# A change to a kernel

A Trainium2 kernel in Tile for eight cores. Each change is traced through the code before it is run; then its result is given, and at the end why.

## The inputs

From the reference program:

~~~python
kernel_name = 'mk_xattn_seq_d1_seqx_r2_3674f1'
~~~

The reference program's inputs, by name, type and shape, before any split over the cores:

~~~text
x: bfloat16 [16, 256, 2048]
ctx_4096: bfloat16 [16, 256, 2048]
mask_Bx1x4096_ff1: bfloat16 [16, 1, 2048]
L0_xattn_W_in: bfloat16 [768, 256]
L0_xattn_b_in: bfloat16 [768]
L0_xattn_W_out: bfloat16 [256, 256]
L0_xattn_b_out: bfloat16 [256]
~~~

## The kernel

This version passes the check below.

~~~python
import numpy as np
import concourse.bass as bass
import concourse.tile as tile
from concourse import libnrt, mybir
BF = mybir.dt.bfloat16
F32 = mybir.dt.float32
ACTF = mybir.ActivationFunctionType
ALU = mybir.AluOpType
PSUM = bass.MemoryType.PSUM
POOL, SP = mybir.EngineType.Pool, mybir.EngineType.SP
STEPS = 8
TOK = 512
C = 256
SCALE = 1.0 / float(np.sqrt(32.0))
EPS = 1e-5
def input_shard_spec():
    act = ("core_a", None, ("core_b", "hbm"))
    return {"x": act, "ctx_4096": act, "mask_Bx1x4096_ff1": act}
def _routes():
    arms = [libnrt.ArmIdentity(k, n=128) for k in range(128)]
    return {a.logical: a.pa for a in arms}
def kernel(tc, ins, outs):
    nc = tc.nc
    x, ctx, msk = ins["x"], ins["ctx_4096"], ins["mask_Bx1x4096_ff1"]
    w_in, b_in = ins["L0_xattn_W_in"], ins["L0_xattn_b_in"]
    w_out, b_out = ins["L0_xattn_W_out"], ins["L0_xattn_b_out"]
    out = outs[0]
    pa_of = _routes()
    eye = np.eye(128, dtype=np.float32)
    sel = np.zeros((8, 32, 4), np.float32)
    for r in range(8):
        for q in range(4):
            for s in range(4):
                sel[r, (r // 4 * 4 + q) * 4 + s, s] = 1.0 / 2048.0
    eye_d = nc.inline_tensor(eye, name="eye_const")
    sel_d = nc.inline_tensor(sel, name="sel_const")
    from contextlib import ExitStack
    with ExitStack() as es:
        def pool(name, bufs, **k):
            return es.enter_context(tc.tile_pool(name=name, bufs=bufs, **k))
        cst = pool("cst", 1)
        big = pool("big", 1)
        wk = pool("wk", 2)
        ps_s = pool("ps_s", 1, space=PSUM)
        ps_u = pool("ps_u", 1, space=PSUM)
        ps_p = pool("ps_p", 2, space=PSUM)
        ra = [big.tile([128, 2, 4, TOK], BF, name=f"ra{p}") for p in range(STEPS)]
        rb = [big.tile([128, 2, 4, TOK], BF, name=f"rb{p}") for p in range(STEPS)]
        gat = [cst.tile([32, 128], F32, name=f"gat{p}") for p in range(STEPS)]
        cc = es.enter_context(tc.collective(
            replica_groups=[list(range(8))],
            shared_outs=[t[:] for t in ra] + [t[:] for t in rb] + [t[:] for t in gat],
            sems=2 * STEPS,
        ))
        es.enter_context(tc.manual_schedule(engines={mybir.EngineType.PE, mybir.EngineType.Activation, mybir.EngineType.DVE, POOL, SP}))
        win = cst.tile([128, 6, C], BF, name="win")
        wout = cst.tile([128, 2, C], BF, name="wout")
        idf = cst.tile([128, 128], F32, name="idf")
        bt = cst.tile([8, 128], BF, name="bt")
        mrow = cst.tile([32, 128], BF, name="mrow")
        mqr = cst.tile([32, 2, 64], BF, name="mqr")
        mb = cst.tile([128, STEPS, TOK], BF, name="mb")
        selt = cst.tile([32, 4], F32, name="selt")
        ctall = big.tile([128, STEPS, 2, TOK], BF, name="ctall")
        xall = big.tile([128, STEPS, 2, TOK], BF, name="xall")
        ct = [ctall[:, p] for p in range(STEPS)]
        xt = [xall[:, p] for p in range(STEPS)]
        def load(eng, dst, src, p):
            eng.dma_start(out=dst[p], in_=src[p].rearrange("(k p) t -> p k t", p=128))
        mq_src = msk.rearrange("b o (jj jp c q) -> c (b o jj) jp q", jj=2, jp=2, c=2, q=64)
        nc.sync.dma_start(out=win[:, 0:4], in_=w_in[0:512].rearrange("(m p) c -> p m c", p=128))
        nc.scalar.dma_start(out=idf[:], in_=eye_d[:, :])
        load(nc.sync, ct, ctx, 0)
        nc.scalar.dma_start(out=win[:, 4:6], in_=w_in[512:768].rearrange("(m p) c -> p m c", p=128))
        nc.sync.dma_start(out=bt[0:6, :], in_=b_in.rearrange("(m p) -> m p", p=128))
        nc.sync.dma_start(out=bt[6:8, :], in_=b_out.rearrange("(m p) -> m p", p=128))
        nc.sync.dma_start(out=mrow[:], in_=msk.rearrange("b o (j t) -> (b o j) t", t=128))
        for c2 in range(2):
            nc.sync.dma_start(out=mqr[c2 * 16:(c2 + 1) * 16], in_=mq_src[c2])
        nc.sync.dma_start(out=wout[:], in_=w_out.rearrange("(m p) c -> p m c", p=128))
        pid = nc.sync.partition_id()
        load(nc.sync, ct, ctx, 1)
        nc.sync.dma_start(out=mb[:, 0:2], in_=msk[0:2].rearrange("b o t -> o b t").broadcast_to([128, 2, TOK]))
        load(nc.sync, xt, x, 0)
        load(nc.sync, ct, ctx, 2)
        load(nc.sync, xt, x, 1)
        nc.sync.dma_start(out=selt[:], in_=sel_d[bass.ds(pid, 1)].rearrange("o r s -> (o r) s"))
        load(nc.sync, ct, ctx, 3)
        load(nc.sync, xt, x, 2)
        nc.sync.dma_start(out=mb[:, 2:8], in_=msk[2:8].rearrange("b o t -> o b t").broadcast_to([128, 6, TOK]))
        for p in range(4, STEPS):
            load(nc.sync, ct, ctx, p)
            load(nc.sync, xt, x, p - 1)
        load(nc.sync, xt, x, STEPS - 1)
        idb = cst.tile([128, 128], BF, name="idb")
        nc.vector.tensor_copy(idb[:], idf[:])
        mh = cst.tile([128, 2], F32, name="mh")
        nc.gpsimd.memset(mh[:], -0.5)
        wT = cst.tile([128, 2, 768], BF, name="wT")
        woT = cst.tile([128, 2, C], BF, name="woT")
        for g in range(2):
            for kt in range(2):
                n = 4 if g == 0 else 2
                t = ps_p.tile([128, 2, 512], BF, name="tw", tag="p")
                for m in range(n):
                    nc.tensor.transpose(t[:, 0, m * 128:(m + 1) * 128], win[:, g * 4 + m, kt * 128:(kt + 1) * 128], idb[:])
                eng = nc.vector.tensor_copy if kt == 0 else nc.scalar.copy
                eng(wT[:, kt, g * 512:g * 512 + n * 128], t[:, 0, 0:n * 128])
        bcol_ps = ps_p.tile([128, 8], BF, name="bcolp", tag="p")
        nc.tensor.transpose(bcol_ps[:], bt[:], idb[0:8, 0:8])
        bcol = cst.tile([128, 8], F32, name="bcol")
        bvb = cst.tile([128, 2], BF, name="bvb")
        nc.vector.tensor_copy(bcol[:], bcol_ps[:])
        nc.vector.tensor_copy(bvb[:], bcol_ps[:, 4:6])
        m01 = cst.tile([32, 2, 64], F32, name="m01")
        anyk = cst.tile([32, 2], F32, name="anyk")
        meff = cst.tile([32, 2, 64], BF, name="meff")
        mk = cst.tile([128, STEPS, 4], F32, name="mk")
        mq = cst.tile([128, 2, STEPS, 2], F32, name="mq")
        b2 = cst.tile([128, 2], F32, name="b2")
        def masks():
            nc.vector.tensor_scalar(out=m01[:], in0=mrow[:].rearrange("r (c k) -> r c k", c=2), scalar1=0.0, scalar2=None, op0=ALU.is_gt)
            nc.vector.tensor_reduce(out=anyk[:], in_=m01[:], axis=mybir.AxisListType.X, op=ALU.max)
            nc.vector.tensor_scalar(out=anyk[:], in0=anyk[:], scalar1=-1.0, scalar2=1.0, op0=ALU.mult, op1=ALU.add)
            nc.vector.tensor_tensor(out=meff[:], in0=m01[:], in1=anyk[:].unsqueeze(2).broadcast_to([32, 2, 64]), op=ALU.max)
            mk_ps = ps_p.tile([128, 64], BF, name="mkp", tag="p")
            nc.tensor.transpose(mk_ps[:, 0:32], meff[:].rearrange("r c k -> r (c k)"), idb[0:32, 0:32])
            nc.tensor.transpose(mk_ps[:, 32:64], mqr[:].rearrange("r c k -> r (c k)"), idb[0:32, 0:32])
            nc.vector.tensor_copy(mk[:].rearrange("p a b -> p (a b)"), mk_ps[:, 0:32])
            nc.vector.tensor_copy(mq[:].rearrange("p a b c -> p (a b c)"), mk_ps[:, 32:64])
        def outweights():
            t = ps_p.tile([128, 2, 512], BF, name="two", tag="p")
            for kt in range(2):
                for m in range(2):
                    nc.tensor.transpose(t[:, kt, m * 128:(m + 1) * 128], wout[:, m, kt * 128:(kt + 1) * 128], idb[:])
            nc.vector.tensor_copy(woT[:], t[:, :, 0:C])
            b2_ps = ps_p.tile([128, 2], F32, name="b2p", tag="p")
            for m in range(2):
                for kt in range(2):
                    nc.tensor.matmul(b2_ps[:, m:m + 1], woT[:, kt, m * 128:(m + 1) * 128], bvb[:, kt:kt + 1],
                                     start=(kt == 0), stop=(kt == 1), skip_group_check=True)
            nc.vector.tensor_add(b2[:], b2_ps[:], bcol[:, 6:8])
        Q, K, V, A, ST, MV, VAR, RS = ({} for _ in range(8))
        def residual(p):
            bm = wk.tile([128, 2, TOK], BF, name="bm", bufs=1)
            for h in range(2):
                nc.vector.tensor_scalar(out=bm[:, h], in0=mb[:, p], scalar1=b2[:, h:h + 1], scalar2=None, op0=ALU.mult)
                nc.gpsimd.tensor_tensor(out=xt[p][:, h], in0=bm[:, h], in1=xt[p][:, h], op=ALU.add)
        def vones(p):
            V[p] = wk.tile([128, 4, 8, 33], BF, name="v")
            nc.gpsimd.tensor_copy(V[p][:, :, :, 32:33], mk[:, p].unsqueeze(2).unsqueeze(3).broadcast_to([128, 4, 8, 1]))
        def qk(p):
            Q[p] = wk.tile([128, 2, TOK], BF, name="q", bufs=1)
            K[p] = wk.tile([128, 2, TOK], BF, name="k", bufs=1)
            for i, m in enumerate((0, 2, 1, 3)):
                ps = ps_s.tile([128, TOK], F32, name=f"qk{i}", tag=f"s{i}")
                for kt in range(2):
                    nc.tensor.matmul(ps[:], wT[:, kt, m * 128:(m + 1) * 128], ct[p][:, kt], start=(kt == 0), stop=(kt == 1))
                if m < 2:
                    nc.vector.tensor_scalar(out=Q[p][:, m], in0=ps[:], scalar1=bcol[:, m:m + 1], scalar2=None, op0=ALU.add)
                else:
                    nc.vector.tensor_copy(K[p][:, m - 2], ps[:])
        def vproj(p, jj):
            ps = ps_p.tile([128, 2, C], F32, name="vp", tag="p")
            for jp in range(2):
                j = jj * 2 + jp
                for kt in range(2):
                    nc.tensor.matmul(ps[:, jp], ct[p][:, kt, j * 128:(j + 1) * 128], wT[:, kt, 512:768], start=(kt == 0), stop=(kt == 1), skip_group_check=True)
            for jp in range(2):
                j = jj * 2 + jp
                nc.scalar.activation(V[p][:, j, :, 0:32], ps[:, jp].rearrange("p (h d) -> p h d", h=8), ACTF.Copy, scale=mk[:, p, j:j + 1])
        def scores(p):
            s = [ps_s.tile([128, 4, 2, 64], F32, name=f"sc{r}", tag=f"s{r}") for r in range(4)]
            A[p] = [wk.tile([128, 4, 2, 64], BF, name=f"a{r}") for r in range(4)]
            q, k = Q[p], K[p]
            for j in range(4):
                for hf in range(2):
                    for c2 in range(2):
                        for r in range(4):
                            tk = slice((2 * j + c2) * 64, (2 * j + c2 + 1) * 64)
                            nc.tensor.matmul(s[r][c2 * 64:(c2 + 1) * 64, j, hf], k[32 * r:32 * r + 32, hf, tk], q[32 * r:32 * r + 32, hf, tk],
                                             start=True, stop=True, skip_group_check=True)
            for r in range(4):
                nc.scalar.activation(A[p][r][:], s[r][:], ACTF.Exp, scale=SCALE)
        def values(p, jj):
            a, v = A[p], V[p]
            u = ps_u.tile([128, 2, 512], F32, name="u")
            for h in range(8):
                for jp in range(2):
                    for c2 in range(2):
                        j = jj * 2 + jp
                        nc.tensor.matmul(u[jp * 64:(jp + 1) * 64, c2, h * 33:(h + 1) * 33], a[h % 4][c2 * 64:(c2 + 1) * 64, j, h // 4],
                                         v[c2 * 64:(c2 + 1) * 64, j, h], start=True, stop=True, skip_group_check=True)
            uv = u[:, :, 0:264].rearrange("p c (h d) -> p c h d", h=8)
            rc = wk.tile([128, 2, 8], F32, name="rc")
            nc.vector.reciprocal(rc[:].unsqueeze(3), uv[:, :, :, 32:33])
            rm = wk.tile([128, 2, 8], F32, name="rm")
            nc.vector.tensor_tensor(out=rm[:], in0=rc[:], in1=mq[:, :, p, jj].unsqueeze(2).broadcast_to([128, 2, 8]), op=ALU.mult)
            att = wk.tile([128, 2, 8, 32], BF, name="att")
            nc.vector.tensor_tensor(out=att[:], in0=uv[:, :, :, 0:32], in1=rm[:].unsqueeze(3).broadcast_to([128, 2, 8, 32]), op=ALU.mult)
            return att
        def turn(p, jj, att):
            tp = ps_p.tile([128, 2, 256], BF, name="tp", tag="p")
            for ch in range(2):
                tv = tp[:, ch].rearrange("p (j c q) -> p c j q", j=2, c=2)
                for c2 in range(2):
                    nc.tensor.transpose(tv[:, c2], att[:, c2].rearrange("p h d -> p (h d)")[:, ch * 128:(ch + 1) * 128], idb[:])
            nc.scalar.copy(ct[p][:, :, jj * 256:(jj + 1) * 256], tp[:])
        def outproj(p):
            ST[p] = wk.tile([128, 4], F32, name="st")
            for m in range(2):
                ps = ps_p.tile([128, TOK], F32, name="op", tag="p")
                for kt in range(2):
                    nc.tensor.matmul(ps[:], woT[:, kt, m * 128:(m + 1) * 128], ct[p][:, kt], start=(kt == 0), stop=(kt == 1))
                nc.vector.scalar_tensor_tensor(out=ra[p][:, m, 0], in0=ps[:], scalar=0.0, in1=xt[p][:, m], op0=ALU.add, op1=ALU.add, accum_out=ST[p][:, m:m + 1])
        def squares(p):
            for m in range(2):
                junk = wk.tile([128, TOK], BF, name="junk", bufs=1)
                nc.scalar.activation(junk[:], ra[p][:, m, 0], ACTF.Square, accum_out=ST[p][:, 2 + m:3 + m])
        def sums(p):
            stp = ps_p.tile([4, 128], F32, name="stp", tag="p")
            nc.tensor.transpose(stp[:], ST[p][:], idf[:])
            sts = wk.tile([4, 128], F32, name="sts")
            nc.vector.tensor_copy(sts[:], stp[:])
            inc = cc.remote_dma_broadcast_einops(gat[p][:], sts[:], remote_sem=cc.sems[p], repeat="R p f -> S (R p) f")
            return inc
        def moments(p, inc):
            cc.wait_inc(cc.sems[p], inc, acquire=[gat[p][:]])
            tot = ps_p.tile([128, 4], F32, name="tot", tag="p")
            nc.tensor.matmul(tot[:], gat[p][:], selt[:], start=True, stop=True)
            mv = MV[p] = wk.tile([128, 4], F32, name="mv")
            nc.vector.tensor_copy(mv[:], tot[:])
            m2 = wk.tile([128, 2], F32, name="m2")
            nc.vector.tensor_tensor(out=m2[:], in0=mv[:, 0:2], in1=mv[:, 0:2], op=ALU.mult)
            var = wk.tile([128, 2], F32, name="var")
            nc.vector.scalar_tensor_tensor(out=var[:], in0=mv[:, 2:4], scalar=EPS, in1=m2[:], op0=ALU.add, op1=ALU.subtract)
            rs = RS[p] = wk.tile([128, 2], F32, name="rs")
            nc.gpsimd.tensor_tensor(out=rs[:], in0=var[:], in1=mh[:], op=ALU.pow)
        def norm(p):
            for m in range(2):
                nc.vector.tensor_scalar(out=ra[p][:, m, 0], in0=ra[p][:, m, 0], scalar1=MV[p][:, m:m + 1], scalar2=RS[p][:, m:m + 1], op0=ALU.subtract, op1=ALU.mult)
        ov = out.rearrange("n (h c) (r t) -> n c h r t", h=2, r=4)
        def ship(p):
            for arm in tc.SwitchCoreId([POOL, SP], n=128):
                rank = arm.logical % 8
                if rank:
                    to = pa_of[arm.logical - rank]
                    dst = ra[p][:, :, rank] if rank < 4 else rb[p][:, :, rank - 4]
                    for h in range(2):
                        cc.remote_dma(dst[:, h], ra[p][:, h, 0], remote_sem=cc.sems[STEPS + p], pid=to.pnc, routing_id=to.rid,
                                      dma_engine_mask=libnrt.get_dma_mask_from_physical(arm.pa.phys, to.phys))
                else:
                    n_inc = 2 * sum(bin(libnrt.get_dma_mask_from_physical(pa_of[arm.logical + r].phys, arm.pa.phys)).count("1") for r in range(1, 8))
                    cc.wait_inc(cc.sems[STEPS + p], n_inc, acquire=[ra[p][:], rb[p][:]])
                    nc.sync.dma_start(out=ov[p], in_=ra[p][:])
                    nc.sync.dma_start(out=ov[8 + p], in_=rb[p][:])
        INC = {}
        qk(0)
        masks()
        vones(0)
        vproj(0, 0)
        vproj(0, 1)
        scores(0)
        outweights()
        for i in range(STEPS + 1):
            if i + 1 < STEPS:
                vones(i + 1)
            if i >= 1:
                outproj(i - 1)
                squares(i - 1)
            if i + 1 < STEPS:
                qk(i + 1)
            if i >= 2:
                moments(i - 2, INC[i - 2])
            if i >= 1:
                INC[i - 1] = sums(i - 1)
            if i < STEPS:
                if i + 1 < STEPS:
                    vproj(i + 1, 0)
                a0 = values(i, 0)
                if i >= 2:
                    norm(i - 2)
                if i + 1 < STEPS:
                    vproj(i + 1, 1)
                a1 = values(i, 1)
                residual(i)
                turn(i, 0, a0)
                turn(i, 1, a1)
            elif i >= 2:
                norm(i - 2)
            if i >= 2:
                ship(i - 2)
            if i + 1 < STEPS:
                scores(i + 1)
        moments(STEPS - 1, INC[STEPS - 1])
        norm(STEPS - 1)
        ship(STEPS - 1)
~~~

## The check

Each version is built for the chip and then run in the instruction-level simulator with its race detector on. The run must end, and the outputs must be finite and agree with the reference within bounds. A version can fail by a data race, a semaphore race, a deadlock, NaN or inf, wrong values, a read of memory that it has not written, or a refusal by the build. The simulator fills memory that was never written with NaN and refuses most reads of bytes that still belong to an earlier tile. Tile gives a tile its slot at its first write; tiles of one tag take their slots in the order in which the code first writes them, while other ready work may be reordered; a deadlock over slots is found when the kernel is built.

## Change 1, to the kernel above

~~~diff
--- before.py
+++ after.py
@@ -41,9 +41,8 @@
         cst = pool("cst", 1)
         big = pool("big", 1)
         wk = pool("wk", 2)
-        ps_s = pool("ps_s", 1, space=PSUM)
-        ps_u = pool("ps_u", 1, space=PSUM)
-        ps_p = pool("ps_p", 2, space=PSUM)
+        ps_s = pool("ps_s", 2, space=PSUM)
+        ps_p = pool("ps_p", 4, space=PSUM)
         ra = [big.tile([128, 2, 4, TOK], BF, name=f"ra{p}") for p in range(STEPS)]
         rb = [big.tile([128, 2, 4, TOK], BF, name=f"rb{p}") for p in range(STEPS)]
         gat = [cst.tile([32, 128], F32, name=f"gat{p}") for p in range(STEPS)]
@@ -56,10 +55,14 @@
         win = cst.tile([128, 6, C], BF, name="win")
         wout = cst.tile([128, 2, C], BF, name="wout")
         idf = cst.tile([128, 128], F32, name="idf")
-        bt = cst.tile([8, 128], BF, name="bt")
+        bt = cst.tile([6, 128], BF, name="bt")
         mrow = cst.tile([32, 128], BF, name="mrow")
         mqr = cst.tile([32, 2, 64], BF, name="mqr")
-        mb = cst.tile([128, STEPS, TOK], BF, name="mb")
+        mrhs = cst.tile([128, STEPS, TOK], BF, name="mrhs")
+        brow = cst.tile([128, C], BF, name="brow")
+        bor = cst.tile([33, C], BF, name="bor")
+        nc.gpsimd.memset(mrhs[:], 0.0)
+        nc.gpsimd.memset(brow[:], 0.0)
         selt = cst.tile([32, 4], F32, name="selt")
         ctall = big.tile([128, STEPS, 2, TOK], BF, name="ctall")
         xall = big.tile([128, STEPS, 2, TOK], BF, name="xall")
@@ -73,21 +76,21 @@
         load(nc.sync, ct, ctx, 0)
         nc.scalar.dma_start(out=win[:, 4:6], in_=w_in[512:768].rearrange("(m p) c -> p m c", p=128))
         nc.sync.dma_start(out=bt[0:6, :], in_=b_in.rearrange("(m p) -> m p", p=128))
-        nc.sync.dma_start(out=bt[6:8, :], in_=b_out.rearrange("(m p) -> m p", p=128))
         nc.sync.dma_start(out=mrow[:], in_=msk.rearrange("b o (j t) -> (b o j) t", t=128))
         for c2 in range(2):
             nc.sync.dma_start(out=mqr[c2 * 16:(c2 + 1) * 16], in_=mq_src[c2])
         nc.sync.dma_start(out=wout[:], in_=w_out.rearrange("(m p) c -> p m c", p=128))
         pid = nc.sync.partition_id()
         load(nc.sync, ct, ctx, 1)
-        nc.sync.dma_start(out=mb[:, 0:2], in_=msk[0:2].rearrange("b o t -> o b t").broadcast_to([128, 2, TOK]))
+        for r in (0, 32):
+            nc.scalar.dma_start(out=bor[r:r + 1, :], in_=b_out.rearrange("(o c) -> o c", o=1))
+            nc.scalar.dma_start(out=mrhs[r:r + 1], in_=msk.rearrange("b o t -> o b t"))
         load(nc.sync, xt, x, 0)
         load(nc.sync, ct, ctx, 2)
         load(nc.sync, xt, x, 1)
         nc.sync.dma_start(out=selt[:], in_=sel_d[bass.ds(pid, 1)].rearrange("o r s -> (o r) s"))
         load(nc.sync, ct, ctx, 3)
         load(nc.sync, xt, x, 2)
-        nc.sync.dma_start(out=mb[:, 2:8], in_=msk[2:8].rearrange("b o t -> o b t").broadcast_to([128, 6, TOK]))
         for p in range(4, STEPS):
             load(nc.sync, ct, ctx, p)
             load(nc.sync, xt, x, p - 1)
@@ -106,18 +109,19 @@
                     nc.tensor.transpose(t[:, 0, m * 128:(m + 1) * 128], win[:, g * 4 + m, kt * 128:(kt + 1) * 128], idb[:])
                 eng = nc.vector.tensor_copy if kt == 0 else nc.scalar.copy
                 eng(wT[:, kt, g * 512:g * 512 + n * 128], t[:, 0, 0:n * 128])
-        bcol_ps = ps_p.tile([128, 8], BF, name="bcolp", tag="p")
-        nc.tensor.transpose(bcol_ps[:], bt[:], idb[0:8, 0:8])
-        bcol = cst.tile([128, 8], F32, name="bcol")
-        bvb = cst.tile([128, 2], BF, name="bvb")
+        bcol_ps = ps_p.tile([128, 6], BF, name="bcolp", tag="p")
+        nc.tensor.transpose(bcol_ps[:], bt[:], idb[0:6, 0:6])
+        bcol = cst.tile([128, 6], F32, name="bcol")
+        bvb = cst.tile([128, 2, 33], BF, name="bvb")
         nc.vector.tensor_copy(bcol[:], bcol_ps[:])
-        nc.vector.tensor_copy(bvb[:], bcol_ps[:, 4:6])
+        nc.vector.tensor_copy(bvb[:], bcol_ps[:, 4:6].unsqueeze(2).broadcast_to([128, 2, 33]))
         m01 = cst.tile([32, 2, 64], F32, name="m01")
         anyk = cst.tile([32, 2], F32, name="anyk")
         meff = cst.tile([32, 2, 64], BF, name="meff")
         mk = cst.tile([128, STEPS, 4], F32, name="mk")
         mq = cst.tile([128, 2, STEPS, 2], F32, name="mq")
-        b2 = cst.tile([128, 2], F32, name="b2")
+        bfull = cst.tile([33, C], F32, name="bfull")
+        bhi = cst.tile([33, C], BF, name="bhi")
         def masks():
             nc.vector.tensor_scalar(out=m01[:], in0=mrow[:].rearrange("r (c k) -> r c k", c=2), scalar1=0.0, scalar2=None, op0=ALU.is_gt)
             nc.vector.tensor_reduce(out=anyk[:], in_=m01[:], axis=mybir.AxisListType.X, op=ALU.max)
@@ -134,32 +138,33 @@
                 for m in range(2):
                     nc.tensor.transpose(t[:, kt, m * 128:(m + 1) * 128], wout[:, m, kt * 128:(kt + 1) * 128], idb[:])
             nc.vector.tensor_copy(woT[:], t[:, :, 0:C])
-            b2_ps = ps_p.tile([128, 2], F32, name="b2p", tag="p")
-            for m in range(2):
-                for kt in range(2):
-                    nc.tensor.matmul(b2_ps[:, m:m + 1], woT[:, kt, m * 128:(m + 1) * 128], bvb[:, kt:kt + 1],
-                                     start=(kt == 0), stop=(kt == 1), skip_group_check=True)
-            nc.vector.tensor_add(b2[:], b2_ps[:], bcol[:, 6:8])
-        Q, K, V, A, ST, MV, VAR, RS = ({} for _ in range(8))
-        def residual(p):
-            bm = wk.tile([128, 2, TOK], BF, name="bm", bufs=1)
-            for h in range(2):
-                nc.vector.tensor_scalar(out=bm[:, h], in0=mb[:, p], scalar1=b2[:, h:h + 1], scalar2=None, op0=ALU.mult)
-                nc.gpsimd.tensor_tensor(out=xt[p][:, h], in0=bm[:, h], in1=xt[p][:, h], op=ALU.add)
+            b2_ps = ps_p.tile([33, C], F32, name="b2p", tag="p")
+            for kt in range(2):
+                nc.tensor.matmul(b2_ps[:], bvb[:, kt], woT[:, kt], start=(kt == 0), stop=(kt == 1))
+            for r in (0, 32):
+                nc.vector.tensor_tensor(out=bfull[r:r + 1], in0=b2_ps[r:r + 1], in1=bor[r:r + 1], op=ALU.add)
+            nc.vector.tensor_copy(brow[0:1], bfull[0:1])
+            nc.vector.tensor_copy(bhi[32:33], bfull[32:33])
+            nc.vector.tensor_tensor(out=brow[32:33], in0=bfull[32:33], in1=bhi[32:33], op=ALU.subtract)
+        Q, K, V, A, U, ATT, ST, MV, RS = ({} for _ in range(9))
+        rc = cst.tile([128, STEPS, 2, 2, 8], F32, name="rc")
         def vones(p):
             V[p] = wk.tile([128, 4, 8, 33], BF, name="v")
             nc.gpsimd.tensor_copy(V[p][:, :, :, 32:33], mk[:, p].unsqueeze(2).unsqueeze(3).broadcast_to([128, 4, 8, 1]))
-        def qk(p):
+        def qproj(p):
             Q[p] = wk.tile([128, 2, TOK], BF, name="q", bufs=1)
+            ps = ps_s.tile([128, 2, TOK], F32, name="qp", tag="s")
+            for m in range(2):
+                for kt in range(2):
+                    nc.tensor.matmul(ps[:, m], wT[:, kt, m * 128:(m + 1) * 128], ct[p][:, kt], start=(kt == 0), stop=(kt == 1), skip_group_check=True)
+                nc.vector.tensor_scalar(out=Q[p][:, m], in0=ps[:, m], scalar1=bcol[:, m:m + 1], scalar2=None, op0=ALU.add)
+        def kproj(p):
             K[p] = wk.tile([128, 2, TOK], BF, name="k", bufs=1)
-            for i, m in enumerate((0, 2, 1, 3)):
-                ps = ps_s.tile([128, TOK], F32, name=f"qk{i}", tag=f"s{i}")
+            ps = ps_s.tile([128, 2, TOK], F32, name="kp", tag="s")
+            for m in range(2):
                 for kt in range(2):
-                    nc.tensor.matmul(ps[:], wT[:, kt, m * 128:(m + 1) * 128], ct[p][:, kt], start=(kt == 0), stop=(kt == 1))
-                if m < 2:
-                    nc.vector.tensor_scalar(out=Q[p][:, m], in0=ps[:], scalar1=bcol[:, m:m + 1], scalar2=None, op0=ALU.add)
-                else:
-                    nc.vector.tensor_copy(K[p][:, m - 2], ps[:])
+                    nc.tensor.matmul(ps[:, m], wT[:, kt, (m + 2) * 128:(m + 3) * 128], ct[p][:, kt], start=(kt == 0), stop=(kt == 1), skip_group_check=True)
+                (nc.scalar.copy if m == 0 else nc.vector.tensor_copy)(K[p][:, m], ps[:, m])
         def vproj(p, jj):
             ps = ps_p.tile([128, 2, C], F32, name="vp", tag="p")
             for jp in range(2):
@@ -170,48 +175,53 @@
                 j = jj * 2 + jp
                 nc.scalar.activation(V[p][:, j, :, 0:32], ps[:, jp].rearrange("p (h d) -> p h d", h=8), ACTF.Copy, scale=mk[:, p, j:j + 1])
         def scores(p):
-            s = [ps_s.tile([128, 4, 2, 64], F32, name=f"sc{r}", tag=f"s{r}") for r in range(4)]
-            A[p] = [wk.tile([128, 4, 2, 64], BF, name=f"a{r}") for r in range(4)]
+            s = [ps_s.tile([128, 2, 4, 2, 64], F32, name="sc", tag="s") for _ in range(2)]
+            A[p] = [wk.tile([128, 2, 4, 2, 64], BF, name=f"a{rr}") for rr in range(2)]
             q, k = Q[p], K[p]
             for j in range(4):
                 for hf in range(2):
                     for c2 in range(2):
                         for r in range(4):
                             tk = slice((2 * j + c2) * 64, (2 * j + c2 + 1) * 64)
-                            nc.tensor.matmul(s[r][c2 * 64:(c2 + 1) * 64, j, hf], k[32 * r:32 * r + 32, hf, tk], q[32 * r:32 * r + 32, hf, tk],
+                            nc.tensor.matmul(s[r // 2][c2 * 64:(c2 + 1) * 64, r % 2, j, hf], k[32 * r:32 * r + 32, hf, tk], q[32 * r:32 * r + 32, hf, tk],
                                              start=True, stop=True, skip_group_check=True)
-            for r in range(4):
-                nc.scalar.activation(A[p][r][:], s[r][:], ACTF.Exp, scale=SCALE)
-        def values(p, jj):
+            for rr in range(2):
+                nc.scalar.activation(A[p][rr][:], s[rr][:], ACTF.Exp, scale=SCALE)
+        def values(p):
             a, v = A[p], V[p]
-            u = ps_u.tile([128, 2, 512], F32, name="u")
-            for h in range(8):
-                for jp in range(2):
-                    for c2 in range(2):
-                        j = jj * 2 + jp
-                        nc.tensor.matmul(u[jp * 64:(jp + 1) * 64, c2, h * 33:(h + 1) * 33], a[h % 4][c2 * 64:(c2 + 1) * 64, j, h // 4],
-                                         v[c2 * 64:(c2 + 1) * 64, j, h], start=True, stop=True, skip_group_check=True)
-            uv = u[:, :, 0:264].rearrange("p c (h d) -> p c h d", h=8)
-            rc = wk.tile([128, 2, 8], F32, name="rc")
-            nc.vector.reciprocal(rc[:].unsqueeze(3), uv[:, :, :, 32:33])
-            rm = wk.tile([128, 2, 8], F32, name="rm")
-            nc.vector.tensor_tensor(out=rm[:], in0=rc[:], in1=mq[:, :, p, jj].unsqueeze(2).broadcast_to([128, 2, 8]), op=ALU.mult)
-            att = wk.tile([128, 2, 8, 32], BF, name="att")
-            nc.vector.tensor_tensor(out=att[:], in0=uv[:, :, :, 0:32], in1=rm[:].unsqueeze(3).broadcast_to([128, 2, 8, 32]), op=ALU.mult)
-            return att
-        def turn(p, jj, att):
-            tp = ps_p.tile([128, 2, 256], BF, name="tp", tag="p")
-            for ch in range(2):
-                tv = tp[:, ch].rearrange("p (j c q) -> p c j q", j=2, c=2)
+            U[p] = [[ps_p.tile([128, 8, 33], F32, name="u", tag="p") for c2 in range(2)] for jj in range(2)]
+            for jj in range(2):
+                for h in range(8):
+                    for jp in range(2):
+                        for c2 in range(2):
+                            j = jj * 2 + jp
+                            nc.tensor.matmul(U[p][jj][c2][jp * 64:(jp + 1) * 64, h], a[h % 4 // 2][c2 * 64:(c2 + 1) * 64, h % 2, j, h // 4],
+                                             v[c2 * 64:(c2 + 1) * 64, j, h], start=True, stop=True, skip_group_check=True)
+        def weigh(p):
+            rm = wk.tile([128, 2, 2, 8], F32, name="rm")
+            att = ATT[p] = wk.tile([128, 2, 2, 8, 32], BF, name="att", bufs=1)
+            for jj in range(2):
                 for c2 in range(2):
-                    nc.tensor.transpose(tv[:, c2], att[:, c2].rearrange("p h d -> p (h d)")[:, ch * 128:(ch + 1) * 128], idb[:])
-            nc.scalar.copy(ct[p][:, :, jj * 256:(jj + 1) * 256], tp[:])
+                    nc.vector.reciprocal(rc[:, p, jj, c2].unsqueeze(2), U[p][jj][c2][:, :, 32:33])
+            nc.vector.tensor_tensor(out=rm[:], in0=rc[:, p], in1=mq[:, :, p].rearrange("p c j -> p j c").unsqueeze(3).broadcast_to([128, 2, 2, 8]), op=ALU.mult)
+            for jj in range(2):
+                for c2 in range(2):
+                    nc.vector.tensor_tensor(out=att[:, jj, c2], in0=U[p][jj][c2][:, :, 0:32], in1=rm[:, jj, c2].unsqueeze(2).broadcast_to([128, 8, 32]), op=ALU.mult)
+        def turn(p):
+            tp = ps_p.tile([128, 2, 512], BF, name="tp", tag="p")
+            for jj in range(2):
+                for c2 in range(2):
+                    for ch in range(2):
+                        tv = tp[:, ch, jj * 256:(jj + 1) * 256].rearrange("p (j c q) -> p c j q", j=2, c=2)
+                        nc.tensor.transpose(tv[:, c2], ATT[p][:, jj, c2].rearrange("p h d -> p (h d)")[:, ch * 128:(ch + 1) * 128], idb[:])
+                nc.scalar.copy(ct[p][:, :, jj * 256:(jj + 1) * 256], tp[:, :, jj * 256:(jj + 1) * 256])
         def outproj(p):
             ST[p] = wk.tile([128, 4], F32, name="st")
             for m in range(2):
                 ps = ps_p.tile([128, TOK], F32, name="op", tag="p")
                 for kt in range(2):
-                    nc.tensor.matmul(ps[:], woT[:, kt, m * 128:(m + 1) * 128], ct[p][:, kt], start=(kt == 0), stop=(kt == 1))
+                    nc.tensor.matmul(ps[:], woT[:, kt, m * 128:(m + 1) * 128], ct[p][:, kt], start=(kt == 0), stop=False)
+                nc.tensor.matmul(ps[:], brow[:, m * 128:(m + 1) * 128], mrhs[:, p], start=False, stop=True)
                 nc.vector.scalar_tensor_tensor(out=ra[p][:, m, 0], in0=ps[:], scalar=0.0, in1=xt[p][:, m], op0=ALU.add, op1=ALU.add, accum_out=ST[p][:, m:m + 1])
         def squares(p):
             for m in range(2):
@@ -255,43 +265,39 @@
                     nc.sync.dma_start(out=ov[p], in_=ra[p][:])
                     nc.sync.dma_start(out=ov[8 + p], in_=rb[p][:])
         INC = {}
-        qk(0)
+        N = STEPS
+        qproj(0)
+        kproj(0)
         masks()
         vones(0)
         vproj(0, 0)
         vproj(0, 1)
         scores(0)
         outweights()
-        for i in range(STEPS + 1):
-            if i + 1 < STEPS:
+        for i in range(N + 2):
+            if i + 1 < N:
                 vones(i + 1)
-            if i >= 1:
+            if i >= 2:
+                moments(i - 2, INC[i - 2])
+            if 1 <= i <= N:
                 outproj(i - 1)
                 squares(i - 1)
-            if i + 1 < STEPS:
-                qk(i + 1)
             if i >= 2:
-                moments(i - 2, INC[i - 2])
-            if i >= 1:
+                norm(i - 2)
+            if i + 1 < N:
+                qproj(i + 1)
+                kproj(i + 1)
+            if 1 <= i <= N:
                 INC[i - 1] = sums(i - 1)
-            if i < STEPS:
-                if i + 1 < STEPS:
-                    vproj(i + 1, 0)
-                a0 = values(i, 0)
-                if i >= 2:
-                    norm(i - 2)
-                if i + 1 < STEPS:
-                    vproj(i + 1, 1)
-                a1 = values(i, 1)
-                residual(i)
-                turn(i, 0, a0)
-                turn(i, 1, a1)
-            elif i >= 2:
-                norm(i - 2)
+            if i < N:
+                values(i)
+                weigh(i)
             if i >= 2:
                 ship(i - 2)
-            if i + 1 < STEPS:
+            if i + 1 < N:
+                vproj(i + 1, 0)
+                vproj(i + 1, 1)
+            if i < N:
+                turn(i)
+            if i + 1 < N:
                 scores(i + 1)
-        moments(STEPS - 1, INC[STEPS - 1])
-        norm(STEPS - 1)
-        ship(STEPS - 1)
~~~

### Trace

1. The diff in order.
 - Pools: `ps_s` gets 2 bufs, `ps_p` 4, `ps_u` goes.
 - `bt` becomes [6,128]; `mb` becomes `mrhs`; `brow` and `bor` are new; two Pool memsets are added.
 - Loads: `b_out` goes to `bor` and the mask to `mrhs`, rows 0 and 32, on the scalar queue.
 - `bcol` has 6 columns; `bvb` is [128,2,33]; `bfull` and `bhi` are new.
 - `outweights` builds a bias row split in two; `residual` goes; `rc` moves to `cst`.
 - `qk` splits into `qproj`/`kproj` on tag `s`; `scores` uses two 2-bank tiles.
 - `values`/`weigh`/`turn` use four `u` tiles on tag `p`.
 - `outproj` gains a bias matmul; the main loop is reordered and runs N+2 trips.

2. PSUM space. A tag `s` tile is [128,2,512] F32, 4 KiB, two banks; two bufs make 4 banks. Tag `p` tiles: `u` is 8·33·4 = 1056 bytes, `tp` 2·512·2 = 2048 bytes, `op` 2048 bytes, each one bank; four bufs make 4. The sum is 8 of 8.

3. SBUF space, in bytes per partition at 32-byte rounding. `big`: 8·8192·2 + 2·16384 = 163840. Old `cst`: about 23232; old `wk`: about 23232; total 210304. Changes in `cst`: `brow` +512, `bor` +512, `bvb` +128, `bfull` +1024, `bhi` +512, `rc` +1024, `b2` −32, so +3680. Changes in `wk`: `bm` −2048, `rc` −128, `rm` +128, `att` one buf of 2048 against two of 1024, `a` 2·2·2048 against 4·2·1024, so −2048. New total 211936. The Trainium skill (SBUF page) gives 224 KiB less 16 KiB scratch, about 208 KiB. It fits with about 900 bytes to spare.

4. Who writes `mrhs` and `brow` before the 128-row matmul reads them? `nc.gpsimd.memset(mrhs[:], 0.0)` and `nc.gpsimd.memset(brow[:], 0.0)` cover every byte. The DMAs into rows 0 and 32 of `mrhs`, and the DVE writes to the same rows of `brow`, are later overlapping writes to tracked tiles, so they are ordered behind. `bor` and `bhi` are written only in rows 0/32 and 32, and read only there. No NaN enters.

5. Bias arithmetic. `b2_ps` = `bvb[:, kt]`.T @ `woT[:, kt]`, shape [33,256], all rows equal, since `bvb` repeats each column 33 times. Row 0 of `bfull` plus `bor` is rounded into `brow[0:1]`; row 32 holds full minus rounded. Against `mrhs` with the mask in rows 0 and 32, the product is (hi+lo)·mask, the old `b2·mask`. In `outproj` the kt pair opens with start and `start=False, stop=True` closes in the same bank; no other group opens there in between. `xt` now holds plain x, and the sum matches. Operands of the row-32 ops all start at partition 32, so no two SBUF inputs start in different quadrants; the PSUM input is single. Closed.

6. Indices. `scores` writes `s[r // 2][..., r % 2, j, hf]`, `values` reads `a[h % 4 // 2][..., h % 2, j, h // 4]`. For h=7: r=3, tile 1, half 1, hf 1; head 7 is rows 96..127 of half 1. Agrees; h=2 gives tile 1, half 0, hf 0, also right. `mq[:, :, p]` is [c,j] turned to [j,c], matching `rc[:, p]` as [jj,c2,8]. `turn` keeps the old column order, with jj offset 256.

7. Row tiles sharing a bank? In `scores` r=0..3 land in tile 0 half 0, tile 0 half 1, tile 1 half 0, tile 1 half 1: four banks, one per row tile. In `values` the two row tiles c2=0 and 1 write `U[p][jj][0]` and `U[p][jj][1]`, separate tiles and so separate banks. jp only changes the column tile. The PSUM page's row-tile warning is met by construction.

8. Does ACT read `tp` half 0 while PE writes half 1 in the same bank? The copy for jj=0 is issued before the jj=1 transposes; both touch one tile, and same-bank accesses by two engines within a tensor are serialised. `qp` and `kp` reads fall in the other bank from the one still being written, and each m is ordered by its own data. `kproj` lets ACT and DVE read different banks. Closed by the tile dependencies.

9. Slots of tag `s`. Trip i: `qp(i+1)`, `kp(i+1)`, then two `sc`. `qp` needs sc0(i) freed by its Exp, issued at the end of trip i−1; the first `sc` needs Q's DVE add, the second K's copies, both earlier. First writes are s[0] at r=0, then s[1] at r=2, in creation order. No cycle.

10. Slots of tag `p`. Last before the loop: vproj 2, `two`, `b2p`, then in trip 0 four `u`: all freed by earlier ACT/DVE work. Trip 4: `tot`, `op`, `op`, `stp`, then four `u`. Their readers (mv copy, two adds, sts copy) all precede `weigh` in DVE order. `vproj(5,0)`, `vproj(5,1)` and `tp` follow `weigh`, which frees the `u` tiles and waits only on PE `values`. ACT then does V, turn copies, Exp in the same order as PE feeds them. Trip 8: `tot`, `op`, `op`, `stp` only; trip 9: `tot(7)`. No cycle.

11. Single buffers. `att` is rewritten by `weigh(i)` after `turn(i-1)` on PE, which precedes it. `q`/`k` of i+1 follow `scores(i)`. V has two bufs: `vones(i+1)` waits for `values(i-1)`, done a trip before. `ct[i]` is overwritten by `turn(i)` after its three projections in trip i−1.

12. Cross-core order. `moments(i-2)` needs every core's `sums(i-2)`, issued in trip i−1 before `ship(i-3)`. Rank 0's wait in `ship(i-2)` needs the others' `norm(i-2)`, which needs rank 0's `sums(i-2)`, already issued. `cc.sems[p]` and `cc.sems[STEPS + p]` stay one per step. The last trip, i=9, does `moments(7)`, `norm(7)`, `ship(7)`: every p exactly once.

13. Weighing. No fault is found. The riskiest new points are the SBUF total with about 900 bytes free and the four `u` tiles filling tag `p`; the second closes through `weigh(i)` before `vproj(i + 1, 0)`. The forecast is a pass, with the narrow space and the 33-row operands as the residual doubt.

Verdict before the run: it passes the check (chance of passing: 82 in 100).

### Result

The version passed the check.

## Why change 1 passed

A near version deadlocked:

~~~text
concourse.bass_interp.DeadlockException: Deadlock detected!
Tile stp_641 (needed by I-642, InstMatmult from kernel.py::232) is waiting for a slot of tag 'p' of pool 'ps_p' (bufs=4); all of that tag's slots are held by u_573, u_574, u_575, u_576.
If the tiles on a line above must be live at the same time, raise bufs= for their tag or give some of them another tag.
Core 0, ins I-644, InstTensorCopy from kernel.py::234 deadlocked waiting for instruction I-642, InstMatmult from kernel.py::232 to complete in instruction I-644
[cut]
~~~

From that version to this one:

~~~diff
--- before.py
+++ after.py
@@ -288,8 +288,9 @@
                 qproj(i + 1)
                 kproj(i + 1)
+            if 1 <= i <= N:
+                INC[i - 1] = sums(i - 1)
             if i < N:
                 values(i)
-            if 1 <= i <= N:
-                INC[i - 1] = sums(i - 1)
+                weigh(i)
             if i >= 2:
                 ship(i - 2)
@@ -298,5 +299,4 @@
                 vproj(i + 1, 1)
             if i < N:
-                weigh(i)
                 turn(i)
             if i + 1 < N:
~~~

The pass depended most on tag `p`. `ps_p` has four bufs and `values(i)` makes four `u` tiles, so every slot is held until `weigh(i)` reads them on the Vector engine.

The near version ran `values(i)`, then `sums(i - 1)`, and reached `weigh(i)` only after both `vproj` calls. `sums` takes a `p` tile, `stp`, and empties it with `nc.vector.tensor_copy(sts[:], stp[:])`. The message shows two links of the cycle: `stp_641`, needed by I-642, waits for a slot held by u_573 to u_576, and the InstTensorCopy I-644 waits for I-642. `manual_schedule` lists DVE, so that copy stays ahead of `weigh(i)`, the only code that frees the slots. The first `sums` is `sums(0)` in trip 1, so this is likely trip 1.

The passing version issues `INC[i - 1] = sums(i - 1)` before `values(i)`, and `weigh(i)` directly after it. `stp` is then copied out before the `u` tiles need its slot.

The rule comes from the message and the code: a tile whose reader precedes the freeing instruction on one in-order engine cannot wait for that instruction's slots.

Trip 0 of the near version placed both `vproj` calls between `values` and `weigh` without stopping there. Their readers run on the Scalar engine, so they do not block the Vector engine.

On a chip. No chip run of this version is shown, and a pass in the simulator leaves that open.

The trace in hindsight. The forecast was right. Step 10 decided it by the order of first writes, `stp` and "then four `u`". That the readers "all precede `weigh` in DVE order" is true of the near version as well, where `stp` came after the `u` tiles.

Step 5 is false in "Row 0 of `bfull` plus `bor`": `bfull` is already `b2_ps` plus `bor`, and `brow[0:1]` is a rounded copy of its row 0.

Step 10 is false where `weigh` "waits only on PE `values`": `att` has `bufs=1`, so it also waits for the `turn(i-1)` transposes, earlier on PE, as step 11 says.

Step 11 is false for p=0 in "three projections in trip i−1": `qproj(0)`, `kproj(0)` and `vproj(0, ...)` run before the loop.

Step 13 is false in "closes through `weigh(i)` before `vproj(i + 1, 0)`": the guard is `sums(i - 1)` before `values(i)`.

The recounts hold: 211936 bytes, about 900 free, 8 PSUM banks. The pass settles the doubts over narrow space and the 33-row operands in the build and simulator.

To carry over. When a group of PSUM tiles is made to fill all bufs of a shared tag, check that each other tile of that tag between the group's writes and its freeing reads has its own reader on an engine that does not have to pass it to reach the freeing read.
